# A change to a kernel

A Trainium2 kernel in Tile for eight cores. Each change is traced through the code before it is run; then its result is given, and at the end why.

## The inputs

From the reference program:

~~~python
kernel_name = 'mk_hybrid_d1_jaxref_r8_0cd0e3'
~~~

The reference program's inputs, by name, type and shape, before any split over the cores:

~~~text
L0_attn_a_x: bfloat16 [4, 512, 128]
L0_attn_a_proj_w: bfloat16 [2, 128, 512]
L0_attn_a_proj_b: bfloat16 [2, 512]
L0_attn_a_reto_w: bfloat16 [2, 128, 128]
L0_attn_a_reto_b: bfloat16 [2, 128]
L0_attn_a_ln1_g: bfloat16 [2, 128]
L0_attn_a_ln1_b: bfloat16 [2, 128]
L0_attn_a_ln2_g: bfloat16 [2, 128]
L0_attn_a_ln2_b: bfloat16 [2, 128]
L0_attn_a_ffn1_w: bfloat16 [2, 128, 512]
L0_attn_a_ffn1_b: bfloat16 [2, 512]
L0_attn_a_ffn2_w: bfloat16 [2, 512, 128]
L0_attn_a_ffn2_b: bfloat16 [2, 128]
L0_attn_a_lnf_g: bfloat16 [128]
L0_attn_a_lnf_b: bfloat16 [128]
L0_attn_b_Wq: bfloat16 [16, 128, 8]
L0_attn_b_Wk: bfloat16 [16, 128, 8]
L0_attn_b_Wv: bfloat16 [16, 128, 8]
L0_attn_b_Wo: bfloat16 [128, 128]
L0_attn_b_bo: bfloat16 [128]
L0_ffn_gate_w: bfloat16 [128, 8]
L0_ffn_w1: bfloat16 [8, 128, 512]
L0_ffn_w3: bfloat16 [8, 128, 512]
L0_ffn_w2: bfloat16 [8, 512, 128]
~~~

## The kernel

This version passes the check below. Lines that stand in the diff are not repeated here, as marked.

~~~python
from contextlib import ExitStack
import numpy as np
import ml_dtypes
from concourse import mybir
import concourse.bass as bass
AF = mybir.ActivationFunctionType
ALU = mybir.AluOpType
AX = mybir.AxisListType
F32 = mybir.dt.float32
BF = mybir.dt.bfloat16
HF = mybir.dt.float16
NEG = -1e30
EPS = 1e-5
def input_shard_spec():
    return {"L0_attn_a_x": (("core_a", "core_b"), None, None)}
def _tables():
    gamma = np.float32(1.0) - np.float32(2.0) ** (-5.0 - np.arange(16, dtype=np.float32))
    g = np.repeat(gamma.astype(np.float64), 8)
    hd = np.arange(128)
    r = np.arange(128)
    var = ((hd[:, None] % 32) // 8 == np.arange(4)[None, :]).astype(np.float64)
    block = (hd[:, None] // 8 == hd[None, :] // 8).astype(np.float64)
# ... lines 23 to 35 stand in the diff
        co = np.stack([one * half, g**256 if half == 0 else one, g**128, one * (1 - half)], 1)
        aug = np.zeros((128, 5))
        aug[9::32, 0] = -60000.0
        aug[10::32, 1] = -60000.0
        aug[8::32, 2:5] = 1.0
        aug[9::32, 3] = 60000.0 * (half == 0)
        aug[10::32, 4] = 60000.0 * (half == 1)
        pf.append(np.concatenate([co, aug], axis=1))
    return cb.astype(ml_dtypes.bfloat16), ch.astype(np.float16), np.stack(pf).astype(np.float32)
def kernel(tc, ins, outs):
    nc = tc.nc
    V, S, T, G, SP = nc.vector, nc.scalar, nc.tensor, nc.gpsimd, nc.sync
    out = outs[0]
    I = {k.replace("L0_attn_a_", "a_").replace("L0_attn_b_", "b_").replace("L0_ffn_", "f_"): v for k, v in ins.items()}
    cb_np, ch_np, pf_np = _tables()
    cb_d, ch_d, pf_d = nc.inline_tensor(cb_np, "cb"), nc.inline_tensor(ch_np, "ch"), nc.inline_tensor(pf_np, "pf")
    pid = nc.partition_id()
    half = pid % 2
    peer = (pid // 2) * 2 + (1 - half)
    groups = [list(range(8))]
    with (
        tc.sbuf_pool(name="const", bufs=1) as cp,
        tc.sbuf_pool(name="work", bufs=2) as wp,
    ):
        P = {}
        def pools(nbig, nsm, nacc):
            es = ExitStack()
            P["big"] = es.enter_context(tc.psum_pool(name="pbig", bufs=nbig))
# ... lines 64 to 69 stand in the diff
        def small(dt=F32, pool="sm"):
            return P[pool].tile([128, 512], dt, name="sm", tag=pool)
        def smallb():
# ... lines 73 to 79 stand in the diff
            return t
# ... lines 81 to 98 stand in the diff
        SP.dma_start(out=rows[:, 0:2, :], in_=I["a_reto_b"][:, :].unsqueeze(0).broadcast_to([128, 2, 128]))
        f1 = cp.tile([128, 2, 512], BF, name="f1")
        SP.dma_start(out=f1[:, 0, :], in_=I["a_ffn1_w"][0])
        fb = cp.tile([128, 2, 4], BF, name="fb")
        SP.dma_start(out=fb[:], in_=I["a_ffn1_b"][:, :].rearrange("l (p c) -> p l c", c=4))
        f2 = cp.tile([128, 2, 4, 128], BF, name="f2")
        SP.dma_start(out=f2[:, 0], in_=I["a_ffn2_w"][0].rearrange("(p c) d -> p c d", c=4))
        SP.dma_start(out=rows[:, 2:4, :], in_=I["a_ffn2_b"][:, :].unsqueeze(0).broadcast_to([128, 2, 128]))
        SP.dma_start(out=pw[:, 1, :], in_=I["a_proj_w"][1])
        SP.dma_start(out=f1[:, 1, :], in_=I["a_ffn1_w"][1])
        SP.dma_start(out=f2[:, 1], in_=I["a_ffn2_w"][1].rearrange("(p c) d -> p c d", c=4))
        SP.dma_start(out=rows[:, 4, :], in_=I["a_lnf_g"][:].unsqueeze(0).broadcast_to([128, 128]))
# ... lines 111 to 116 stand in the diff
        wqkv = cp.tile([128, 3, 16, 8], BF, name="wqkv")
        for k, nm in enumerate(("b_Wq", "b_Wk", "b_Wv")):
# ... lines 119 to 137 stand in the diff
        G.memset(mhalf[:], -0.5)
# ... lines 139 to 146 stand in the diff
            mv = wp.tile([128, n, 2], F32, name="mv" + tag, tag="mv")
            for t in range(n):
                V.bn_stats(st[:, t, :], x[:, t, :])
            for t in range(n):
                V.bn_aggr(mv[:, t, :], st[:, t, :])
            return mv
        def rsqrt(mv, n, tag, mul=None, add=EPS):
            ve = wp.tile([128, n], F32, name="ve" + tag, tag="ve")
            if mul is None:
                V.tensor_scalar(ve[:], mv, add, None, ALU.add)
            else:
                V.tensor_scalar(ve[:], mv, mul, add, ALU.mult, ALU.add)
            rs = wp.tile([128, n], F32, name="rs" + tag, tag="rs")
            G.tensor_tensor(rs[:], ve[:], mhalf[:, 0:n], ALU.pow)
            return rs
        def center(x, mv, rs, n, tag, fine=False):
            xc = wp.tile([128, n, 128], HF, name="xc" + tag, tag="xc%d" % n)
            dg = wp.tile([128, n, 128], HF, name="dg" + tag, tag="dg%d" % n)
            for t in range(n):
                V.tensor_scalar(xc[:, t, :], x[:, t, :], mv[:, t, 0:1], None, ALU.subtract)
            if fine:
                xl = wp.tile([128, n, 128], HF, name="xl" + tag, tag="xl%d" % n)
                for t in range(n):
                    V.scalar_tensor_tensor(xl[:, t, :], x[:, t, :], mv[:, t, 0:1], xc[:, t, :], ALU.subtract, ALU.subtract)
            p = small()
            for t in range(n):
                V.tensor_scalar(dg[:, t, :], ident, rs[:, t:t + 1], None, ALU.mult)
                T.matmul(p[:, t * 128:(t + 1) * 128], lhsT=xc[:, t, :], rhs=dg[:, t, :], start=True, stop=not fine)
                if fine:
                    T.matmul(p[:, t * 128:(t + 1) * 128], lhsT=xl[:, t, :], rhs=dg[:, t, :], start=False, stop=True)
            return p
        def ln_T(x, n, tag, fine=False):
            mv = stats(x, n, tag)
            return center(x, mv, rsqrt(mv[:, :, 1], n, tag), n, tag, fine)
        xr = cp.tile([128, 2, 128], F32, name="xr")
        ubuf = cp.tile([128, 2, 128], HF, name="ubuf")
        uall = cp.tile([128, 8, 256], HF, name="uall")
        def retention(l):
            nt = 4 if l == 0 else 2
# ... lines 186 to 303 stand in the diff
                inter(sR[:, 1], 2, 1)
# ... lines 305 to 310 stand in the diff
                inter(rB[:, 0], 2, 1)
                inter(rB[:, 1], 3, 1, True)
            gd = wp.tile([128, 256], HF, name="gd")
            po = small()
            for t in range(2):
                c = slice(t * 128, (t + 1) * 128)
                V.scalar_tensor_tensor(gd[:, c], ret[:, c], 0.5, gt[:, c], ALU.mult, ALU.mult)
                T.matmul(po[:, c], lhsT=gd[:, c], rhs=rw[:, l, :], start=True, stop=True)
# ... lines 319 to 340 stand in the diff
            V.tensor_tensor(xr[:], pf2[:, 0:256].rearrange("p (t c) -> p t c", t=2), xrb[:], ALU.add)
        with tc.manual_schedule(engines={ET.PE, ET.DVE, ET.Activation}):
# ... lines 343 to 362 stand in the diff
            xT = wp.tile([128, 256], HF, name="xTm")
            V.tensor_copy(xT[:], pt[:, 0:256])
            xTl = wp.tile([128, 256], HF, name="xTl")
            V.tensor_tensor(xTl[:], pt[:, 0:256], xT[:], ALU.subtract)
            pl = small()
            for t in range(2):
                T.matmul(pl[:, t * 8:(t + 1) * 8], lhsT=xT[:, t * 128:(t + 1) * 128], rhs=gwb[:], start=True, stop=False)
                T.matmul(pl[:, t * 8:(t + 1) * 8], lhsT=xTl[:, t * 128:(t + 1) * 128], rhs=gwb[:], start=False, stop=True)
            lg = wp.tile([128, 2, 8], F32, name="lg")
            V.tensor_copy(lg[:], pl[:, 0:16].rearrange("p (t e) -> p t e", t=2))
            mx = wp.tile([128, 2, 8], F32, name="mx")
            for t in range(2):
                V.max(out=mx[:, t, :], in_=lg[:, t, :])
            sm = wp.tile([128, 2], F32, name="smid")
            V.tensor_tensor(sm[:], mx[:, :, 0], mx[:, :, 1], ALU.add)
            df = wp.tile([128, 2, 8], F32, name="df")
            for t in range(2):
                V.tensor_scalar(df[:, t, :], lg[:, t, :], 2.0, sm[:, t:t + 1], ALU.mult, ALU.subtract)
            tg = wp.tile([128, 2, 8], F32, name="tg")
            S.activation(tg[:], df[:], AF.Tanh, scale=0.5)
            ge = wp.tile([128, 2, 8], F32, name="ge")
            for t in range(2):
                V.tensor_scalar(ge[:, t, :], lg[:, t, :], mx[:, t, 1:2], None, ALU.is_ge)
            gate = wp.tile([128, 2, 8], HF, name="gate")
            V.scalar_tensor_tensor(gate[:].rearrange("p t e -> p (t e)"), tg[:].rearrange("p t e -> p (t e)"), 1.0, ge[:].rearrange("p t e -> p (t e)"), ALU.add, ALU.mult)
            xg = wp.tile([128, 8, 256], HF, name="xg")
            acc = small()
            def gates(q):
                pg = big()
                for e4 in range(4):
                    e = 4 * q + e4
                    for t in range(2):
                        T.matmul(pg[:, e4 * 256 + t * 128: e4 * 256 + (t + 1) * 128], lhsT=gate[:, t, e:e + 1].broadcast_to([128, 128]), rhs=ident, start=True, stop=True)
                V.tensor_tensor(xg[:, 4 * q:4 * q + 4, :], pg[:].rearrange("p (e n) -> p e n", e=4), xT[:].unsqueeze(1).broadcast_to([128, 4, 256]), ALU.mult)
            def up(e, w, rhs):
                p = big()
                wv = w[:, e, :].rearrange("p (q c) -> p c q", c=4)
                for c in range(4):
                    T.matmul(p[:, c * 256:(c + 1) * 256], lhsT=wv[:, c, :], rhs=rhs, start=True, stop=True)
                return p
            sil = wp.tile([128, 8, 1024], HF, name="sil", bufs=1)
            hs = wp.tile([128, 8, 4, 256], HF, name="hs", bufs=1)
            def silu(e):
                a = up(e, w1, xT[:])
                S.activation(sil[:, e, :], a[:], AF.Silu)
            def down(e):
                for t in range(2):
                    for c in range(4):
                        T.matmul(acc[:, t * 128:(t + 1) * 128], lhsT=hs[:, e, c, t * 128:(t + 1) * 128], rhs=w2[:, e, c, :], start=(e == 0 and t == 0 and c == 0), stop=(e == 7 and c == 3), skip_group_check=True)
            silu(0)
            silu(1)
            gates(0)
            gates(1)
            for e in range(8):
                b = up(e, w3, xg[:, e, :])
                V.tensor_tensor(hs[:, e].rearrange("p c n -> p (c n)"), b[:], sil[:, e, :], ALU.mult)
                if e + 2 < 8:
                    silu(e + 2)
                if e > 0:
                    down(e - 1)
            down(7)
            xo = cp.tile([128, 2, 128], odt, name="xo" + nm)
# ... lines 425 to 438 stand in the diff
        pt = ln_T(x2, 2, "at")
        x2b = cp.tile([128, 2, 128], F32, name="x2b")
        G.tensor_tensor(x2b[:], x2[:], bo[:].unsqueeze(1).broadcast_to([128, 2, 128]), ALU.add)
        xTo = cp.tile([128, 2, 128], HF, name="xTo")
        V.tensor_copy(xTo[:], pt[:, 0:256].rearrange("p (t n) -> p t n", t=2))
        xall = cp.tile([128, 8, 256], HF, name="xall")
        with tc.collective(replica_groups=groups, shared_outs=[xall[:]], sems=1, stream="x") as cc:
            (recv,) = cc.sems
            n = cc.remote_dma_broadcast_einops(xall[:], xTo[:].rearrange("p t n -> p (t n)"), remote_sem=recv, repeat="R p f -> S p R f")
            cc.wait_inc(recv, n, acquire=[xall[:]])
        es.close()
        es = pools(2, 3, 1)
        xTp = cp.tile([128, 2, 128], HF, name="xTp")
# ... lines 452 to 458 stand in the diff
            p = big()
            for i in range(4):
                T.matmul(p[:, i * 256:(i + 1) * 256], lhsT=wx[:, w, i], rhs=src[:], start=True, stop=True)
            return p[:].rearrange("p (i t n) -> p i t n", i=4, t=2)
# ... lines 463 to 470 stand in the diff
        rc = wp.tile([128, 256], F32, name="rc")
        ao = wp.tile([128, 256], HF, name="ao")
        pTs = {}
        p1t = {}
        def p1mm(g, jp):
            t, il = grp[g]
            nb = 2 + 2 * t
# ... lines 478 to 484 stand in the diff
                    j = 2 * jp + jj
                    o = jj * 512 + ii * W
                    ops.append(lambda o=o, j=j, i=i, ii=ii: T.matmul(ps[:, o:o + W], lhsT=qx[32 * j:32 * j + 32, i, t, :], rhs=kx[32 * j:32 * j + 32, i, 0:nb, :], start=(ii == 0), stop=False, skip_group_check=True))
            def fin():
                for jj in range(2):
                    for ii in range(len(il)):
                        o = jj * 512 + (ii + 1) * W
                        T.matmul(ps[:, o - 256:o - 128], lhsT=identb, rhs=mN, start=False, stop=True, skip_group_check=True)
                V.tensor_reduce(nmx[:, t, il[0]:il[-1] + 1, 64 * jp + 8:64 * jp + 64:32].rearrange("p i j -> p j i"), ps[:].rearrange("p (j i n) -> p j i n", j=2, n=W), AX.X, ALU.max, negate=True)
            return ops, fin
        def q2(g):
            t, il = grp[g]
            pq = p1t[g]
            for ii, i in enumerate(il):
                T.matmul(pq[:, ii * 128:(ii + 1) * 128], lhsT=wx[:, 0, i], rhs=xTo[:, t, :], start=True, stop=False)
                T.matmul(pq[:, ii * 128:(ii + 1) * 128], lhsT=nmx[:, t, i, :], rhs=ident, start=False, stop=True)
            S.activation(qx2[:, il[0]:il[-1] + 1, t, :], pq[:, 0:128 * len(il)].rearrange("p (i n) -> p i n", n=128), AF.Identity, bias=aug(t))
        def p2mm(g, jp):
            t, il = grp[g]
            nb = 2 + 2 * t
            W = nb * 128
            if g not in pTs:
                pTs[g] = wp.tile([128, 4, len(il), W], HF, name="pT%d" % t, tag="pT", bufs=3)
            pT = pTs[g]
            if g >= 4:
                ps = big()
                pss = [ps[:, 0:512], ps[:, 512:1024]]
            else:
                pss = [small() for _ in range(2)]
            ops = []
            for ii, i in enumerate(il):
                for b in range(nb):
                    for jj in range(2):
                        j = 2 * jp + jj
                        o = ii * W + b * 128
                        ops.append(lambda o=o, j=j, i=i, b=b, ii=ii, jj=jj: T.matmul(pss[jj][:, o:o + 128], lhsT=kx[32 * j:32 * j + 32, i, b, :], rhs=qx2[32 * j:32 * j + 32, i, t, :], start=(ii == 0 and b == 0), stop=False, skip_group_check=True))
            def fin():
                for jj in range(2):
                    for ii in range(len(il)):
                        o = (ii + 1) * W
                        T.matmul(pss[jj][:, o - 256:o - 128], lhsT=identb, rhs=mT, start=False, stop=True, skip_group_check=True)
                    if g < 4:
                        S.activation(pT[:, 2 * jp + jj], pss[jj][:].rearrange("p (i n) -> p i n", n=W), AF.Exp, scale=float(1.0 / np.sqrt(8.0)))
                if g >= 4:
                    S.activation(pT[:, 2 * jp:2 * jp + 2], ps[:].rearrange("p (j i n) -> p j i n", j=2, n=W), AF.Exp, scale=float(1.0 / np.sqrt(8.0)))
            return ops, fin
        def both(a, b):
            (o1, f1_), (o2, f2_) = a, b
            n = max(len(o1), len(o2)) // 2
            for k in range(n):
                for o in (o1, o2):
                    for f in o[2 * k:2 * k + 2]:
                        f()
            f2_()
            f1_()
        def one(a):
            for f in a[0]:
                f()
            a[1]()
        def av(g, part):
            t, il = grp[g]
            pT = pTs[g]
            nb = 2 + 2 * t
            order = [b for b in range(nb) if b != nb - 2] + [nb - 2]
# ... lines 549 to 555 stand in the diff
        def norm(t):
            c = slice(t * 128, (t + 1) * 128)
# ... lines 558 to 564 stand in the diff
            S.activation(kx[:, :, 0::2, :], pk, AF.Identity, bias=aug(2))
            V.tensor_copy(xTp[:].rearrange("p t n -> p (t n)"), xall[:, bass.ds(peer, 1), :].rearrange("p o f -> p (o f)"))
            V.tensor_scalar(qx[:, :, 1, :], p[:, :, 1, :], aug(1), None, ALU.add)
            vproj(xTo, 0, V.tensor_copy)
# ... lines 569 to 575 stand in the diff
            one(p1mm(1, 0))
            q2(0)
            one(p1mm(1, 1))
            nd = small(pool="acc")
            for g in range(6):
                if g < 4:
                    both(p2mm(g, 0), p1mm(g + 2, 1))
                else:
                    one(p2mm(g, 0))
                if g < 5:
                    q2(g + 1)
                if g > 0:
                    av(g - 1, 0)
                if g < 4:
                    both(p2mm(g, 1), p1mm(g + 2, 0))
                else:
                    one(p2mm(g, 1))
                if g > 0:
                    av(g - 1, 1)
                if g == 2:
                    norm(0)
            av(5, 0)
            av(5, 1)
            norm(1)
        po = small()
        for t in range(2):
            T.matmul(po[:, t * 128:(t + 1) * 128], lhsT=ao[:, t * 128:(t + 1) * 128], rhs=woT[:], start=True, stop=True)
# ... lines 603 to 609 stand in the diff
            (recv,) = cc.sems
            n = cc.remote_dma_broadcast_einops(oall[:], x4[:].rearrange("p t n -> p (t n)"), remote_sem=recv, repeat="R p f -> S p R f")
            cc.wait_inc(recv, n, acquire=[oall[:]])
        ov = oall[:].rearrange("p (b h) (t d) -> p b h t d", h=2, t=2)
        od = out[:, :, :].rearrange("b (c p) d -> p b c d", p=128)
        for h in range(2):
            SP.dma_start(out=od[:, :, h, :], in_=ov[:, :, h, 0, :])
            S.dma_start(out=od[:, :, 3 - h, :], in_=ov[:, :, h, 1, :])
        es.close()
~~~

## The check

Each version is built for the chip and then run in the instruction-level simulator with its race detector on. The run must end, and the outputs must be finite and agree with the reference within bounds. A version can fail by a data race, a semaphore race, a deadlock, NaN or inf, wrong values, a read of memory that it has not written, or a refusal by the build. The simulator fills memory that was never written with NaN and refuses most reads of bytes that still belong to an earlier tile. Tile gives a tile its slot at its first write; tiles of one tag take their slots in the order in which the code first writes them, while other ready work may be reordered; a deadlock over slots is found when the kernel is built.

## Change 1, to the kernel above

~~~diff
--- before.py
+++ after.py
@@ -23,13 +23,12 @@
     ident = np.eye(128)
     tri = (r[None, :] >= r[:, None]).astype(np.float64)
     onesexp = np.broadcast_to((np.arange(32)[None, :] // 8 == np.arange(4)[:, None]).astype(np.float64).reshape(1, 128), (128, 128))
-    wvmask = np.broadcast_to(var.T.reshape(1, 512), (128, 512))
     causal_n = np.where(r[None, :] <= r[:, None], 0.0, NEG)
-    cb = np.concatenate([ident, tri, block, onesexp, wvmask, causal_n, causal_n.T], axis=1)
+    cb = np.concatenate([onesexp, ident, causal_n, causal_n.T], axis=1)
     tq = g[:, None] ** r[None, :]
     tk = (g[:, None] ** -r[None, :].astype(float))[:, None, :] * var[:, :, None]
     tkl = g[None, :] ** (128.0 - r[:, None])
-    ch = np.concatenate([ident, tq, tk.reshape(128, 512), tkl], axis=1)
+    ch = np.concatenate([ident, tq, tk.reshape(128, 512), tkl, tri, block], axis=1)
     pf = []
     for half in (0, 1):
         one = np.ones(128)
@@ -64,6 +63,8 @@
             P["sm"] = es.enter_context(tc.psum_pool(name="psm", bufs=nsm))
             if nacc:
                 P["acc"] = es.enter_context(tc.psum_pool(name="pacc", bufs=nacc))
+            else:
+                P["fp"] = es.enter_context(tc.psum_pool(name="pfill", bufs=1)).tile([128, 512], F32, name="fillp")
             return es
         def big():
             return P["big"].tile([128, 1024], F32, name="big", tag="big")
@@ -73,7 +74,7 @@
             return small(BF)
         def smallh():
             return small(HF)
-        es = pools(2, 4, 0)
+        es = pools(2, 3, 0)
         def load(shape, dt, src, name, eng=SP):
             t = cp.tile(shape, dt, name=name)
             eng.dma_start(out=t[:], in_=src)
@@ -81,18 +82,19 @@
         S.preload_act_table(AF.Gelu)
         x0 = cp.tile([128, 4, 128], BF, name="x0")
         xd = I["a_x"][0]
-        offs = (half, 1 - half, 3 - half, half + 2)
-        for s in (0, 2, 1, 3):
-            SP.dma_start(out=x0[:, s, :], in_=xd[bass.ds(offs[s] * 128, 128), :])
-        ch = load(list(ch_np.shape), HF, ch_d[:, :], "cht", S)
+        pa = S.partition_id() % 2
+        for eng, s, off in ((SP, 0, half), (SP, 2, 3 - half), (S, 1, 1 - pa), (S, 3, pa + 2)):
+            eng.dma_start(out=x0[:, s, :], in_=xd[bass.ds(off * 128, 128), :])
+        ch = load(list(ch_np.shape), HF, ch_d[:, :], "cht")
         vec = cp.tile([16, 128], BF, name="vec")
-        for k, nm in enumerate(("a_ln1_g", "a_ln1_b", "a_ln2_g", "a_ln2_b")):
-            S.dma_start(out=vec[2 * k:2 * k + 2, :], in_=I[nm][:, :])
+        S.dma_start(out=vec[0:2, :], in_=I["a_ln1_g"][:, :])
+        S.dma_start(out=vec[2:4, :], in_=I["a_ln1_b"][:, :])
         S.dma_start(out=vec[8:16, :], in_=I["a_proj_b"][:, :].rearrange("l (c d) -> (l c) d", c=4))
         pw = cp.tile([128, 2, 512], BF, name="pw")
         SP.dma_start(out=pw[:, 0, :], in_=I["a_proj_w"][0])
         brow = load([1, 2, 512], BF, I["a_proj_b"][:, :].unsqueeze(0), "brow", S)
-        cb = load(list(cb_np.shape), BF, cb_d[:, :], "cbt", S)
+        S.dma_start(out=vec[4:6, :], in_=I["a_ln2_g"][:, :])
+        S.dma_start(out=vec[6:8, :], in_=I["a_ln2_b"][:, :])
         pf = load([128, pf_np.shape[2]], F32, pf_d[bass.ds(half, 1), :, :].rearrange("o p f -> p (o f)"), "pft")
         rw = load([128, 2, 128], BF, I["a_reto_w"][:, :, :].rearrange("l d f -> d l f"), "rw")
         rows = cp.tile([128, 6, 128], BF, name="rows")
@@ -111,6 +113,7 @@
         SP.dma_start(out=rows[:, 5, :], in_=I["a_lnf_b"][:].unsqueeze(0).broadcast_to([128, 128]))
         lnf = rows[:, 4:6, :]
         gwb = load([128, 8], BF, I["f_gate_w"][:, :], "gwb")
+        cb = load(list(cb_np.shape), BF, cb_d[:, :], "cbt")
         w1 = load([128, 8, 512], BF, I["f_w1"][:, :, :].rearrange("e d f -> d e f"), "w1")
         w3 = load([128, 8, 512], BF, I["f_w3"][:, :, :].rearrange("e d f -> d e f"), "w3")
         w2 = load([128, 8, 4, 128], BF, I["f_w2"][:, :, :].rearrange("e (p c) d -> p e c d", c=4), "w2")
@@ -119,19 +122,19 @@
             SP.dma_start(out=wqkv[:, k, :, :], in_=I[nm][:, :, :].rearrange("h d k -> d h k"))
         wo = load([128, 128], BF, I["b_Wo"][:, :], "wo")
         bo = load([128, 128], BF, I["b_bo"][:].unsqueeze(0).broadcast_to([128, 128]), "bo")
-        identb, tri, block = cb[:, 0:128], cb[:, 128:256], cb[:, 256:384]
-        onesexp = cb[:, 384:512].rearrange("p (i c) -> p i c", i=4)
-        wvmask = cb[:, 512:1024].rearrange("p (i c) -> p i c", i=4)
-        mN, mT = cb[:, 1024:1152], cb[:, 1152:1280]
+        onesexp = cb[:, 0:128].rearrange("p (i c) -> p i c", i=4)
+        identb, mN, mT = cb[:, 128:256], cb[:, 256:384], cb[:, 384:512]
         ident, tq = ch[:, 0:128], ch[:, 128:256]
         tk = ch[:, 256:768].rearrange("p (i n) -> p i n", i=4)
-        tkl = ch[:, 768:896]
+        tkl, tri, block = ch[:, 768:896], ch[:, 896:1024], ch[:, 1024:1152]
         co = lambda c: pf[:, c:c + 1]
         aug = lambda c: pf[:, 4 + c:5 + c]
         def fill(n):
-            p = small()
             for _ in range(n):
-                T.matmul(p[:, 0:256], lhsT=identb, rhs=cb[:, 0:256], start=True, stop=True)
+                T.matmul(P["fp"][:, 0:256], lhsT=ident, rhs=ch[:, 0:256], start=True, stop=True)
+        def table(func, dep):
+            tt = wp.tile([128, 1], F32, name="tbl", tag="tbl")
+            S.activation(tt[:], dep, func, scale=0.0)
         ones = cp.tile([1, 128], HF, name="ones")
         G.memset(ones[:], 1.0)
         mhalf = cp.tile([128, 4], F32, name="mhalf")
@@ -139,8 +142,14 @@
         vT = cp.tile([128, 16], F32, name="vT")
         hb = cp.tile([128, 2], F32, name="hb")
         b1 = cp.tile([128, 2, 4], F32, name="b1")
-        wvx = cp.tile([128, 3, 4, 128], BF, name="wvx")
-        bvx = cp.tile([1, 2, 4, 128], BF, name="bvx")
+        vxr = cp.tile([128, 2, 2, 544], HF, name="vxr")
+        G.memset(vxr[:], 0.0)
+        vxa = cp.tile([128, 4, 544], HF, name="vxa")
+        G.memset(vxa[:], 0.0)
+        def diag(v):
+            return v.rearrange("p (i x) -> p i x", x=136)[:, :, 0:128].rearrange("p i (j c) -> p i j c", c=32)[:, :, :, 0:8]
+        def heads(v):
+            return v.rearrange("p (j i d) -> p i j d", i=4, d=8)
         ET = mybir.EngineType
         def stats(x, n, tag):
             st = wp.tile([128, n, 6], F32, name="st" + tag, tag="st")
@@ -186,118 +195,127 @@
             own = [0, 2] if l == 0 else [0, 1]
             if l == 0:
                 mv = stats(x0, 4, "0")
-                pt = center(x0, mv, rsqrt(mv[:, :, 1], 4, "00", 1.0 + EPS, EPS * EPS), 4, "0")
-                vt = smallb()
-                T.transpose(vt[:, 0:16], vec[:], identb[0:16, 0:16])
+                rs00 = rsqrt(mv[:, :, 1], 4, "00", 1.0 + EPS, EPS * EPS)
+                vt = small()
+                T.matmul(vt[:, 0:16], lhsT=vec[:], rhs=ident[0:16, 0:16], start=True, stop=True)
                 V.tensor_copy(vT[:], vt[:, 0:16])
+                V.tensor_scalar(hb[:], vT[:, 8:16].rearrange("p (l c) -> p l c", l=2)[:, :, 3], 0.5, None, ALU.mult)
+                pt = center(x0, mv, rs00, 4, "0")
             else:
+                fill(14)
                 pt = ln_T(xr, 2, "a1")
             xT = wp.tile([128, nt, 128], HF, name="xT%d" % l)
-            V.tensor_scalar(xT[:], pt[:, 0:nt * 128].rearrange("p (t n) -> p t n", t=nt), vT[:, l:l + 1], vT[:, 2 + l:3 + l], ALU.mult, ALU.add)
             if l == 0:
-                V.tensor_scalar(hb[:], vT[:, 8:16].rearrange("p (l c) -> p l c", l=2)[:, :, 3], 0.5, None, ALU.mult)
                 rs = rsqrt(mv[:, 0::2, 1], 2, "01")
+                pv4 = pt[:].rearrange("p (t n) -> p t n", t=4)
+                V.tensor_scalar(xT[:, 0::2, :], pv4[:, 0::2, :], vT[:, l:l + 1], vT[:, 2 + l:3 + l], ALU.mult, ALU.add)
+                S.activation(xT[:, 1::2, :], pv4[:, 1::2, :], AF.Identity, bias=vT[:, 2 + l:3 + l], scale=vT[:, l:l + 1])
+            else:
+                V.tensor_scalar(xT[:, 0, :], pt[:, 0:128], vT[:, l:l + 1], vT[:, 2 + l:3 + l], ALU.mult, ALU.add)
+                S.activation(xT[:, 1, :], pt[:, 128:256], AF.Identity, bias=vT[:, 2 + l:3 + l], scale=vT[:, l:l + 1])
             xo_ap = xT[:, 0::2, :] if l == 0 else xT[:]
             pbias = lambda c: vT[:, 8 + 4 * l + c:9 + 4 * l + c]
             kvs = [0, 1, 3] if l == 0 else [0, 1]
             kn = wp.tile([128, 3, 128], HF, name="kn")
             vn = wp.tile([128, 3, 128], HF, name="vn")
-            qk = big()
+            qk = small()
+            vx = vxr[:, l]
             def kvrow(u, t):
                 pk = small()
                 T.matmul(pk[:, 0:256], lhsT=xT[:, t, :], rhs=pw[:, l, 128:384], start=True, stop=False)
                 T.matmul(pk[:, 0:256], lhsT=ones[:], rhs=brow[:, l, 128:384], start=False, stop=True)
                 V.tensor_tensor(kn[:, u, :], pk[:, 0:128], tkl, ALU.mult)
                 S.copy(vn[:, u, :], pk[:, 128:256])
+                if t in own:
+                    S.copy(diag(vx[:, own.index(t)]), heads(pk[:, 128:256]))
             def states():
                 pu = small()
                 n = len(kvs)
                 for u in range(n):
                     T.matmul(pu[:, u * 128:(u + 1) * 128], lhsT=kn[:, u, :], rhs=vn[:, u, :], start=True, stop=True)
                 return pu
-            if l == 1:
+            T.matmul(qk[:, 256:512], lhsT=pw[:, l, 128:256], rhs=xo_ap, start=True, stop=True)
+            T.matmul(qk[:, 0:256], lhsT=pw[:, l, 0:128], rhs=xo_ap, start=True, stop=True)
+            kx = wp.tile([128, 4, 2, 128], HF, name="kx")
+            qT = wp.tile([128, 2, 128], HF, name="qT")
+            scT = wp.tile([128, 2, 4, 4, 128], HF, name="scT")
+            def kxe(t):
+                V.scalar_tensor_tensor(kx[:, :, t, :], qk[:, 256 + t * 128:384 + t * 128].unsqueeze(1).broadcast_to([128, 4, 128]), pbias(1), tk, ALU.add, ALU.mult)
+            def scores(t):
+                ps = [big(), big()]
+                for i in range(4):
+                    for j in range(4):
+                        T.matmul(ps[j // 2][:, j % 2 * 512 + i * 128: j % 2 * 512 + (i + 1) * 128], lhsT=kx[32 * j:32 * j + 32, i, t, :], rhs=qT[32 * j:32 * j + 32, t, :], start=True, stop=True)
+                d = [scT[:, t, 2 * jp:2 * jp + 2].rearrange("p j i n -> p (j i) n") for jp in range(2)]
+                src = [p[:].rearrange("p (a n) -> p a n", n=128) for p in ps]
+                V.tensor_tensor(d[0], src[0], tri.unsqueeze(1).broadcast_to([128, 8, 128]), ALU.mult)
+                S.copy(d[1], src[1])
+                G.affine_select(out=d[1], in_=d[1], pattern=[[0, 8], [1, 128]], compare_op=ALU.is_ge, fill=0.0, base=0, channel_multiplier=-1)
+            def qeva():
+                V.scalar_tensor_tensor(qT[:], qk[:, 0:256].rearrange("p (t n) -> p t n", t=2), pbias(0), tq.unsqueeze(1).broadcast_to([128, 2, 128]), ALU.add, ALU.mult)
+            qs = wp.tile([128, 4, 128], HF, name="qs")
+            xob = wp.tile([128, 256], HF, name="xob")
+            th = wp.tile([128, 256], HF, name="th")
+            gt = wp.tile([128, 256], HF, name="gt")
+            xrb = wp.tile([128, 2, 128], F32, name="xrb", tag="xrb")
+            def gate():
+                pxo = small()
+                T.matmul(pxo[:, 0:256], lhsT=pw[:, l, 384:512], rhs=xo_ap, start=True, stop=True)
+                S.activation(xob[:], pxo[:, 0:256], AF.Identity, bias=pbias(3))
+                S.activation(th[:], pxo[:, 0:256], AF.Tanh, bias=hb[:, l:l + 1], scale=0.5)
+            def scaled():
+                for c in range(4):
+                    S.activation(qs[:, c, :], qT[:, min(c, 1), :], AF.Copy, scale=co(c))
+            if l == 0:
+                kxe(0)
+                qeva()
+                kvrow(0, 0)
+                kxe(1)
+                scores(0)
+                kvrow(1, 1)
+                kvrow(2, 3)
+                pu = states()
+                sR = wp.tile([128, 3, 128], HF, name="sR")
+                pk2 = small()
+                T.matmul(pk2[:, 0:128], lhsT=xT[:, 2, :], rhs=pw[:, l, 256:384], start=True, stop=False)
+                T.matmul(pk2[:, 0:128], lhsT=ones[:], rhs=brow[:, l, 256:384], start=False, stop=True)
+                S.copy(diag(vx[:, 1]), heads(pk2[:, 0:128]))
+                V.tensor_tensor(sR[:], pu[:, 0:384].rearrange("p (t c) -> p t c", t=3), block.unsqueeze(1).broadcast_to([128, 3, 128]), ALU.mult)
+                scores(1)
+                gate()
+                scaled()
+                for t in range(2):
+                    G.tensor_scalar(xr[:, t, :], x0[:, 2 * t, :], mv[:, 2 * t, 0:1], rs[:, t:t + 1], ALU.subtract, ALU.mult)
+            else:
                 kvrow(0, 0)
                 kvrow(1, 1)
-            T.matmul(qk[:, 512:768], lhsT=pw[:, l, 128:256], rhs=xo_ap, start=True, stop=True)
-            T.matmul(qk[:, 0:256], lhsT=pw[:, l, 0:128], rhs=xo_ap, start=True, stop=True)
-            if l == 1:
+                kxe(0)
+                qeva()
                 pu = states()
-            kx = wp.tile([128, 4, 2, 128], HF, name="kx")
-            qT = wp.tile([128, 2, 128], HF, name="qT")
-            def kxe(t):
-                V.scalar_tensor_tensor(kx[:, :, t, :], qk[:, 512 + t * 128:640 + t * 128].unsqueeze(1).broadcast_to([128, 4, 128]), pbias(1), tk, ALU.add, ALU.mult)
-            kxe(0)
-            V.scalar_tensor_tensor(qT[:], qk[:, 0:256].rearrange("p (t n) -> p t n", t=2), pbias(0), tq.unsqueeze(1).broadcast_to([128, 2, 128]), ALU.add, ALU.mult)
-            if l == 1:
                 V.tensor_tensor(ubuf[:], pu[:, 0:256].rearrange("p (t c) -> p t c", t=2), block.unsqueeze(1).broadcast_to([128, 2, 128]), ALU.mult)
                 with tc.collective(replica_groups=groups, shared_outs=[uall[:]], sems=1, stream="u") as cc:
                     (recv,) = cc.sems
                     n = cc.remote_dma_broadcast_einops(uall[:], ubuf[:].rearrange("p t c -> p (t c)"), remote_sem=recv, repeat="R p f -> S p R f")
                     cc.wait_inc(recv, n, acquire=[uall[:]])
-            kxe(1)
-            qs = wp.tile([128, 4, 128], HF, name="qs")
-            for c in range(4):
-                G.tensor_scalar(qs[:, c, :], qT[:, min(c, 1), :], co(c), None, ALU.mult)
-            vx = wp.tile([128, 2, 4, 128], HF, name="vx")
-            def vxp(t):
-                pv = small()
-                T.matmul(pv[:], lhsT=xT[:, own[t], :], rhs=wvx[:, l], start=True, stop=False)
-                T.matmul(pv[:], lhsT=ones[:], rhs=bvx[:, l], start=False, stop=True)
-                S.copy(vx[:, t], pv[:].rearrange("p (i c) -> p i c", i=4))
-            scT = wp.tile([128, 2, 4, 4, 128], HF, name="scT")
-            def scores(t, jp):
-                ps = big()
-                for i in range(4):
-                    for jj in range(2):
-                        j = 2 * jp + jj
-                        T.matmul(ps[:, jj * 512 + i * 128: jj * 512 + (i + 1) * 128], lhsT=kx[32 * j:32 * j + 32, i, t, :], rhs=qT[32 * j:32 * j + 32, t, :], start=True, stop=True)
-                d = scT[:, t, 2 * jp:2 * jp + 2].rearrange("p j i n -> p (j i) n")
-                src = ps[:].rearrange("p (a n) -> p a n", n=128)
-                if jp == 0:
-                    V.tensor_tensor(d, src, tri.unsqueeze(1).broadcast_to([128, 8, 128]), ALU.mult)
-                else:
-                    S.copy(d, src)
-                    G.affine_select(out=d, in_=d, pattern=[[0, 8], [1, 128]], compare_op=ALU.is_ge, fill=0.0, base=0, channel_multiplier=-1)
-            if l == 0:
-                for q in range(2):
-                    V.tensor_tensor(wvx[:, q], pw[:, q, 256:384].unsqueeze(1).broadcast_to([128, 4, 128]), wvmask, ALU.mult) if q == 0 else None
-                    G.tensor_tensor(bvx[:, q], brow[:, q, 256:384].unsqueeze(1).broadcast_to([1, 4, 128]), wvmask[0:1], ALU.mult)
-            scores(0, 1)
-            scores(0, 0)
-            vxp(0)
-            scores(1, 1)
-            scores(1, 0)
-            pxo = small()
-            T.matmul(pxo[:, 0:256], lhsT=pw[:, l, 384:512], rhs=xo_ap, start=True, stop=True)
-            if l == 0:
-                for u, t in enumerate(kvs):
-                    kvrow(u, t)
-                pu = states()
-                sR = wp.tile([128, 3, 128], HF, name="sR")
-                V.tensor_tensor(sR[:], pu[:, 0:384].rearrange("p (t c) -> p t c", t=3), block.unsqueeze(1).broadcast_to([128, 3, 128]), ALU.mult)
-            vxp(1)
-            xob = wp.tile([128, 256], HF, name="xob")
-            S.activation(xob[:], pxo[:, 0:256], AF.Identity, bias=pbias(3))
-            th = wp.tile([128, 256], HF, name="th")
-            S.activation(th[:], pxo[:, 0:256], AF.Tanh, bias=hb[:, l:l + 1], scale=0.5)
-            if l == 0:
-                for t in range(2):
-                    V.tensor_scalar(xr[:, t, :], x0[:, 2 * t, :], mv[:, 2 * t, 0:1], rs[:, t:t + 1], ALU.subtract, ALU.mult)
-            xrb = wp.tile([128, 2, 128], F32, name="xrb", tag="xrb")
+                scores(0)
+                kxe(1)
+                fill(4)
+                scores(1)
+                gate()
+                scaled()
             G.tensor_tensor(xrb[:], xr[:], rows[:, l:l + 1, :].broadcast_to([128, 2, 128]), ALU.add)
-            gt = wp.tile([128, 256], HF, name="gt")
             V.scalar_tensor_tensor(gt[:], th[:], 1.0, xob[:], ALU.add, ALU.mult)
             ret = small()
-            def av(t, jp):
+            def av(t):
                 for i in range(4):
-                    for j in (2 * jp, 2 * jp + 1):
-                        T.matmul(ret[32 * j:32 * j + 32, t * 128:(t + 1) * 128], lhsT=vx[:, t, i, 32 * j:32 * j + 32], rhs=scT[:, t, j, i, :], start=(t == 0 and i == 0), stop=False, skip_group_check=True, tile_position=(0, 32 * j))
+                    for j in range(4):
+                        T.matmul(ret[32 * j:32 * j + 32, t * 128:(t + 1) * 128], lhsT=vx[:, t, 128 * i + 32 * j:128 * i + 32 * j + 32], rhs=scT[:, t, j, i, :], start=(t == 0 and i == 0), stop=False, skip_group_check=True, tile_position=(0, 32 * j))
             def inter(R, c, t, stop=False):
                 T.matmul(ret[:, t * 128:(t + 1) * 128], lhsT=R, rhs=qs[:, c, :], start=False, stop=stop, skip_group_check=True)
-            av(0, 0)
-            av(0, 1)
-            av(1, 0)
-            av(1, 1)
+            fill(4)
+            av(0)
+            fill(2)
+            av(1)
             if l == 0:
                 inter(sR[:, 1], 0, 0)
                 inter(sR[:, 0], 1, 1)
@@ -305,6 +323,7 @@
                 inter(sR[:, 2], 3, 1, True)
             else:
                 rB = wp.tile([128, 2, 128], HF, name="rB")
+                fill(2)
                 V.tensor_copy(rB[:].rearrange("p t c -> p (t c)"), uall[:, bass.ds(peer, 1), :].rearrange("p o f -> p (o f)"))
                 inter(ubuf[:, 0], 1, 1)
                 inter(rB[:, 0], 0, 0)
@@ -319,22 +338,23 @@
             V.tensor_tensor(xr[:], po[:, 0:256].rearrange("p (t c) -> p t c", t=2), xrb[:], ALU.add)
         def ffn(l):
             xrb = wp.tile([128, 2, 128], F32, name="xrb", tag="xrb")
+            fill(14)
             if l == 0:
                 V.tensor_copy(b1[:], fb[:])
             pt = ln_T(xr, 2, "f%d" % l)
             G.tensor_tensor(xrb[:], xr[:], rows[:, 2 + l:3 + l, :].broadcast_to([128, 2, 128]), ALU.add)
             xT2 = wp.tile([128, 256], HF, name="xT2")
-            V.tensor_scalar(xT2[:], pt[:, 0:256], vT[:, 4 + l:5 + l], vT[:, 6 + l:7 + l], ALU.mult, ALU.add)
-            if l == 0:
-                V.tensor_tensor(wvx[:, 1], pw[:, 1, 256:384].unsqueeze(1).broadcast_to([128, 4, 128]), wvmask, ALU.mult)
+            V.tensor_scalar(xT2[:, 0:128], pt[:, 0:128], vT[:, 4 + l:5 + l], vT[:, 6 + l:7 + l], ALU.mult, ALU.add)
+            S.activation(xT2[:, 128:256], pt[:, 128:256], AF.Identity, bias=vT[:, 6 + l:7 + l], scale=vT[:, 4 + l:5 + l])
             hh = wp.tile([128, 4, 256], HF, name="hh")
             f1v = f1[:, l, :].rearrange("p (q c) -> p c q", c=4)
-            ph = [big(), big()]
+            ph = [big(), big(), small(), small()]
             for c in range(4):
-                d = ph[c % 2][:, (c // 2) * 512:(c // 2) * 512 + 256]
+                d = ph[c][:, 0:256]
                 T.matmul(d, lhsT=f1v[:, c, :], rhs=xT2[:], start=True, stop=True)
                 S.activation(hh[:, c, :], d, AF.Gelu, bias=b1[:, l, c:c + 1])
             pf2 = small()
+            fill(3)
             for c in range(4):
                 for t in range(2):
                     T.matmul(pf2[:, t * 128:(t + 1) * 128], lhsT=hh[:, c, t * 128:(t + 1) * 128], rhs=f2[:, l, c, :], start=(c == 0 and t == 0), stop=(c == 3), skip_group_check=True)
@@ -343,20 +363,19 @@
             for l in range(2):
                 retention(l)
                 ffn(l)
-        def normalize(x, mv, rs, n, dt, tag):
-            xh = wp.tile([128, n, 128], dt, name="xh" + tag, tag="xh" + str(dt))
-            for t in range(n):
-                V.tensor_scalar(xh[:, t, :], x[:, t, :], mv[:, t, 0:1], rs[:, t:t + 1], ALU.subtract, ALU.mult)
-            return xh
         es.close()
-        es = pools(3, 2, 0)
+        es = pools(2, 3, 0)
+        x0b = cp.tile([128, 2, 128], F32, name="x0b")
+        G.tensor_tensor(x0b[:], x0[:, 0::2, :], lnf[:, 1:2, :].broadcast_to([128, 2, 128]), ALU.add)
+        x1 = cp.tile([128, 2, 128], F32, name="x1")
+        fill(14)
         mv = stats(xr, 2, "lf")
         rs = rsqrt(mv[:, :, 1], 2, "lf")
-        xhf = normalize(xr, mv, rs, 2, F32, "lf")
-        x1 = cp.tile([128, 2, 128], F32, name="x1")
-        V.tensor_tensor(xhf[:], xhf[:], lnf[:, 0:1, :].broadcast_to([128, 2, 128]), ALU.mult)
-        V.tensor_tensor(xhf[:], xhf[:], lnf[:, 1:2, :].broadcast_to([128, 2, 128]), ALU.add)
-        V.tensor_tensor(x1[:], xhf[:], x0[:, 0::2, :], ALU.add)
+        xhf = wp.tile([128, 2, 128], F32, name="xhf")
+        for t in range(2):
+            V.scalar_tensor_tensor(xhf[:, t, :], xr[:, t, :], mv[:, t, 0:1], lnf[:, 0, :], ALU.subtract, ALU.mult)
+        for t in range(2):
+            V.scalar_tensor_tensor(x1[:, t, :], xhf[:, t, :], rs[:, t:t + 1], x0b[:, t, :], ALU.mult, ALU.add)
         def moe(x, odt, nm):
             fill(14)
             pt = ln_T(x, 2, nm, True)
@@ -425,14 +444,13 @@
             V.scalar_tensor_tensor(xo[:].rearrange("p t c -> p (t c)"), acc[:, 0:256], 0.5, x[:].rearrange("p t c -> p (t c)"), ALU.mult, ALU.add)
             return xo
         x2 = moe(x1, F32, "m0")
-        V.tensor_tensor(wvx[:, 2], wqkv[:, 2].rearrange("p h k -> p (h k)").unsqueeze(1).broadcast_to([128, 4, 128]), wvmask, ALU.mult)
         wx = cp.tile([128, 2, 4, 128], BF, name="wx")
         G.memset(wx[:], 0.0)
         for k in range(2):
             for i in range(4):
                 G.tensor_copy(wx[:, k, i].rearrange("p (j c) -> p j c", j=4)[:, :, 0:8], wqkv[:, k].rearrange("p (j i) d -> p i j d", i=4)[:, i])
-        pwo = smallb()
-        T.transpose(pwo[:, 0:128], wo[:], identb)
+        pwo = small()
+        T.matmul(pwo[:, 0:128], lhsT=wo[:], rhs=ident, start=True, stop=True)
         woT = cp.tile([128, 128], BF, name="woT")
         V.tensor_copy(woT[:], pwo[:, 0:128])
         fill(14)
@@ -452,7 +470,6 @@
         qx = cp.tile([128, 4, 2, 128], HF, name="qx")
         qx2 = cp.tile([128, 4, 2, 128], HF, name="qx2")
         kx = cp.tile([128, 4, 4, 128], HF, name="kxb")
-        vx = cp.tile([128, 4, 4, 128], HF, name="vxb")
         nmx = cp.tile([128, 2, 4, 128], HF, name="nmx")
         V.memset(nmx[:], 0.0)
         def proj(w, src):
@@ -463,8 +480,8 @@
         def vproj(src, o, cp_):
             for t in range(2):
                 pv = small()
-                T.matmul(pv[:], lhsT=src[:, t, :], rhs=wvx[:, 2], start=True, stop=True)
-                cp_(vx[:, 2 * t + o], pv[:].rearrange("p (i c) -> p i c", i=4))
+                T.matmul(pv[:, 0:128], lhsT=src[:, t, :], rhs=wqkv[:, 2].rearrange("p h k -> p (h k)"), start=True, stop=True)
+                cp_(diag(vxa[:, 2 * t + o]), heads(pv[:, 0:128]))
         nd = None
         first = [True] * 4
         grp = [(0, (0, 1)), (0, (2, 3))] + [(1, (i,)) for i in range(4)]
@@ -478,7 +495,7 @@
             W = nb * 128
             ps = big()
             p1t[g] = ps
-            T.matmul(ps[:, 0:256], lhsT=identb, rhs=cb[:, 0:256], start=True, stop=True, skip_group_check=True)
+            T.matmul(ps[:, 0:256], lhsT=identb, rhs=cb[:, 128:384], start=True, stop=True, skip_group_check=True)
             ops = []
             for ii, i in enumerate(il):
                 for jj in range(2):
@@ -549,7 +566,7 @@
             for b in order[part * nb // 2:(part + 1) * nb // 2]:
                 for ii, i in enumerate(il):
                     for j in range(4):
-                        T.matmul(nd[32 * j:32 * j + 32, t * 128:(t + 1) * 128], lhsT=vx[:, b, i, 32 * j:32 * j + 32], rhs=pT[:, j, ii, b * 128:(b + 1) * 128], start=first[j], stop=False, skip_group_check=True, tile_position=(0, 32 * j))
+                        T.matmul(nd[32 * j:32 * j + 32, t * 128:(t + 1) * 128], lhsT=vxa[:, b, 128 * i + 32 * j:128 * i + 32 * j + 32], rhs=pT[:, j, ii, b * 128:(b + 1) * 128], start=first[j], stop=False, skip_group_check=True, tile_position=(0, 32 * j))
                         first[j] = False
                     for j in range(4):
                         T.matmul(nd[32 * j:32 * j + 32, 256 + t * 128:256 + (t + 1) * 128], lhsT=onesexp[:, i, :], rhs=pT[:, j, ii, b * 128:(b + 1) * 128], start=False, stop=(t == 1 and i == 3 and b == order[-1]), skip_group_check=True, tile_position=(0, 32 * j))
@@ -558,7 +575,7 @@
             V.reciprocal(rc[:, c], nd[:, 256 + t * 128:384 + t * 128])
             V.tensor_tensor(ao[:, c], nd[:, c], rc[:, c], ALU.mult)
         with tc.manual_schedule(engines={ET.PE, ET.DVE, ET.Activation}):
-            S.preload_act_table(AF.Exp)
+            table(AF.Exp, xTo[:, 0, 0:1])
             p = proj(0, xTo)
             V.tensor_scalar(qx[:, :, 0, :], p[:, :, 0, :], aug(0), None, ALU.add)
             pk = proj(1, xTo)
@@ -569,7 +586,6 @@
             p = proj(1, xTp)
             S.activation(kx[:, :, 1, :], p[:, :, 0, :], AF.Identity, bias=aug(3))
             S.activation(kx[:, :, 3, :], p[:, :, 1, :], AF.Identity, bias=aug(4))
-            fill(3)
             one(p1mm(0, 0))
             one(p1mm(0, 1))
             vproj(xTp, 1, S.copy)
@@ -603,7 +619,7 @@
         x3 = cp.tile([128, 2, 128], F32, name="x3")
         V.tensor_tensor(x3[:], po[:, 0:256].rearrange("p (t c) -> p t c", t=2), x2b[:], ALU.add)
         es.close()
-        es = pools(3, 2, 0)
+        es = pools(2, 3, 0)
         x4 = moe(x3, BF, "m1")
         oall = cp.tile([128, 8, 256], BF, name="oall")
         with tc.collective(replica_groups=groups, shared_outs=[oall[:]], sems=1, stream="o") as cc:
~~~

### Trace

1. The hunks in order:
   - `_tables`: `cb` becomes onesexp, ident, causal_n, causal_n.T (512 columns); `ch` gains tri and block (1152 columns).
   - `pools`: a one-bank `pfill` tile `P["fp"]` where `nacc` is 0; the first call becomes `pools(2, 3, 0)`.
   - Loads: `x0` on two queues with `pa`; `vec` split differently; `cb` loaded later.
   - Views re-indexed; `fill` writes `P["fp"]`; `table` is new; `vxr`, `vxa`, `diag`, `heads` replace `wvx`, `bvx`.
   - `retention`: `qk` becomes a small tile, `scores` takes two big tiles, and order and engines change.
   - `ffn`: `ph` uses two big and two small tiles; `xT2` is split over DVE and ACT.
   - Final norm: `normalize` removed, `x0b` added; pools `(3,2,0)` become `(2,3,0)`.
   - Attention: `vproj`, `av` and the warm-up operand change; `preload_act_table(AF.Exp)` becomes `table`; `fill(3)` is removed.

2. Constants. In `cb`, onesexp is 0:128, ident 128:256, causal_n 256:384, its transpose 384:512, as the views say. In `ch`, the widths 128+128+512+128 put tri at 896:1024 and block at 1024:1152, also as sliced. The p1 warm-up reads `cb[:, 128:384]`, so -1e30 enters `ps[:, 0:256]`. Does it survive? The first op at o=0 has `start=(ii == 0)` and W is 256 or 512, so it covers columns 0:256 and overwrites. No trace of it remains.

3. PSUM banks. `(2,3,0)` takes 2*2 + 3 + 1 = 8; `(2,3,1)` takes 4 + 3 + 1 = 8 without fp. Each phase fits exactly in eight.

4. Is `P["fp"]` used after its pool closed? During attention the entry is stale. The printed `fill(3)` there is removed. `fill(14)` before `ln_T(x2, 2, "at")` stands ahead of `es.close()`. The last `pools(2, 3, 0)` rebinds fp before `moe(x3...)`. No visible fill meets the stale tile. The fill reads `ch[:, 0:256]`, ident and tq, both finite.

5. `x0` offsets. The old tuple was half, 1-half, 3-half, half+2 for s=0..3. The new pairs are s=0 half, s=2 3-half, s=1 1-pa, s=3 pa+2, with `pa` the same parity read on ACT. All four slots are written. Whether `S.partition_id()` exists as an engine method cannot be seen from the lines; it stays a small risk.

6. `vec`. Rows 0:2, 2:4, 4:6, 6:8, 8:16 are all written, in the old places. `lhsT=vec[:]` with a 16x16 identity gives [128,16] in F32, the same transpose. The mix of BF and HF operands already occurs in `T.matmul(pk..., lhsT=xT, rhs=pw)`, and neither operand is fp32.

7. `diag`. 544 = 4*136, so element (i,j,d) sits at 136i + 32j + d = 128i + 32j + (8i + d). The reader takes `128 * i + 32 * j` for 32 columns, so it sees v at offset 8i+d, which is where `var` had its ones: (hd%32)//8 == i. The largest address is 408+96+7 = 511. `heads` reads hd = 32j+8i+d. For i=0, j=0 this is 0..7 into 0..7; for i=2, j=1, hd 48..55 goes to 304..311, which block 256+32 holds at offset 16. The remaining columns come from `G.memset(vxr[:], 0.0)` and the like for `vxa`, and Tile orders these with the copies and matmuls.

8. Are all vx slots filled? For l=0, `own` is [0,2]: `kvrow(0, 0)` writes slot 0, tiles 1 and 3 are not in `own`, and `pk2` from `xT[:, 2, :]` with the brow v bias writes slot 1. For l=1 both `kvrow` calls write. In attention `vproj` covers 2t+o for o=0,1, that is 0..3. The weights `wqkv[:, 2]` flatten to h*8+k with h=4j+i, matching `heads`. No slot is missed.

9. Small slots, three, under manual order. For l=0 the first writes are vt, pt, qk, pk0, pk1, pk3, pu, pk2, pxo, ret, po. `pk0` takes the place of vt or pt, both read before `kvrow`. `qk` lives until `kxe(1)`, issued on DVE right after kn 0 and before the score multiply. Every later tile waits only on reads already issued earlier on DVE or ACT. For l=1: pt, qk, pk0, pk1, pu. With qk held until `kxe(1)`, pk1 needs pt freed, which the two `xT` reads do; pu needs pk0 freed, which kn, vn and the diag copy do. None of these reads depends on pu. `kxe(1)` follows the DVE part of `scores(0)`, which needs `kxe(0)`, `qeva` and both big slots (step 10). No cycle.

10. Big slots. `scores(0)` takes both; `scores(1)` waits for one DVE multiply and one ACT copy issued earlier. PE between them does `kvrow`, `states` and `pk2`, whose consumers are also in order. In `moe`, two big tiles rotate: `silu(0)`, `silu(1)`, gates, then b and a alternating. b is freed by a multiply needing only `sil[:, e]`, written earlier. No cycle. In `ffn` the fourth small, `pf2`, needs pt freed, which happens when `xT2` is made, before the first hidden matmul runs.

11. PSUM collisions. The Trainium skill's PSUM page says two engines on one bank and quadrant collide, reads included. `xT` and `xT2` are now read from one pt by DVE and ACT. Tile tracks same-bank pairs of two engines within a tensor and serializes them, so this closes. For row tiles j=0..3, `ps[j // 2]` at `j % 2 * 512` gives each j its own bank, so two row tiles never share one.

12. Accumulation. `ret` starts at t=0, i=0 for each j, each in its own 32-partition quadrant; t=1 writes other columns with cleared bits, then `inter` adds. The skill's per-quadrant clearing keeps one j from harming another. The two `qk` groups each use one matmul, so the second start destroys no sum.

13. Values. `qk` k half is at 256:512 and `kxe(t)` reads 256+128t. `qs` on ACT scales qT by `co(c)`: the same product. `AF.Copy` with a pointer scale is a question for the builder; the ScalarE pages give scale as an immediate or a [128,1] pointer and mention Copy only for special operand handling, so a refusal is not shown. `x1` is ((x-mean)*gain)*rs + (x0+bias), algebraically the old one. `xr` on GpSimd touches SBUF only. `mv` and `rs` have two slots: the next rs after "01" takes the slot of "00".

14. `table` computes exp(0*x), reads written `xTo`, and writes a tile nobody reads. The ScalarE page says the back end places a load before each activation that needs one, so removing the preload costs no correctness. Removed names `wvx`, `bvx`, `wvmask` and `normalize` have no remaining printed use.

15. SBUF. `vxr` and `vxa` add 4352 bytes each, x0b 1024, ch 512; removed are wvx 3072, bvx 2048, the two work vx slots 4096, vxb 4096 and 1536 of cb. The sum shrinks.

16. Weighing: no failure was found. The riskiest new access is the skewed `diag` write against the 128-stride read, closed by 136i = 128i + 8i and the memsets. The remaining doubts are the ACT `partition_id` and the Copy scale, both build matters. A pass is expected.

Verdict before the run: it passes the check (chance of passing: 82 in 100).

### Result

The version passed the check.

## Why change 1 passed

A near version deadlocked:

~~~text
concourse.bass_interp.DeadlockException: Deadlock detected!
Tile big_513 (needed by I-516, InstMatmult from kernel.py::248) is waiting for a slot of tag 'big' (without tag= or offset=, a tile's tag is its name) of pool 'pbig' (bufs=2); all of that tag's slots are held by big_478, big_512.
If the tiles on a line above must be live at the same time, raise bufs= for their tag or give some of them another tag.
Core 0, ins I-517, InstMatmult from kernel.py::248 deadlocked waiting for instruction I-516, InstMatmult from kernel.py::248 to start in instruction I-517
[cut]
~~~

From that version to this one:

~~~diff
--- before.py
+++ after.py
@@ -219,5 +219,5 @@
             kn = wp.tile([128, 3, 128], HF, name="kn")
             vn = wp.tile([128, 3, 128], HF, name="vn")
-            qk = big()
+            qk = small()
             vx = vxr[:, l]
             def kvrow(u, t):
@@ -235,5 +235,5 @@
                     T.matmul(pu[:, u * 128:(u + 1) * 128], lhsT=kn[:, u, :], rhs=vn[:, u, :], start=True, stop=True)
                 return pu
-            T.matmul(qk[:, 512:768], lhsT=pw[:, l, 128:256], rhs=xo_ap, start=True, stop=True)
+            T.matmul(qk[:, 256:512], lhsT=pw[:, l, 128:256], rhs=xo_ap, start=True, stop=True)
             T.matmul(qk[:, 0:256], lhsT=pw[:, l, 0:128], rhs=xo_ap, start=True, stop=True)
             kx = wp.tile([128, 4, 2, 128], HF, name="kx")
@@ -241,5 +241,5 @@
             scT = wp.tile([128, 2, 4, 4, 128], HF, name="scT")
             def kxe(t):
-                V.scalar_tensor_tensor(kx[:, :, t, :], qk[:, 512 + t * 128:640 + t * 128].unsqueeze(1).broadcast_to([128, 4, 128]), pbias(1), tk, ALU.add, ALU.mult)
+                V.scalar_tensor_tensor(kx[:, :, t, :], qk[:, 256 + t * 128:384 + t * 128].unsqueeze(1).broadcast_to([128, 4, 128]), pbias(1), tk, ALU.add, ALU.mult)
             def scores(t):
                 ps = [big(), big()]
~~~

The tightest place is `scores` in `retention(1)`. Its `ps = [big(), big()]` takes both slots of a tag with `bufs=2`, while `qk` still awaits its last read, `kxe(1)`, which is written after `scores(0)`. The line that keeps this right is `qk = small()`.

In the near version `qk = big()` held one slot and `ps[0]` took the other. With i=0, the matmuls for j=0 and 1 write `ps[0]`, and j=2 needs `ps[1]`, so PE stops there. The i=1 to 3 matmuls that complete `ps[0]` queue behind it. On DVE, under `tc.manual_schedule`, the multiply by `tri` waits for all of `ps[0]`, and `kxe(1)` waits behind that multiply, so `qk` never frees its slot.

The message names tag 'big' of 'pbig' (bufs=2), `big_513` waiting and `big_478`, `big_512` holding. These fit `ps[1]`, `qk` and `ps[0]`: moving `qk` to a small tile is all that the repair changes, and it passed. In `retention(0)`, `kxe(1)` precedes `scores(0)`, so no such cycle arises there.

As a small tile, `qk` fits one bank: k in columns 256:512 and q in 0:256. Of the three small slots it holds one; `pk1` follows the reads of `pt`, and `pu` follows those of `pk0`.

The deciding rule is the code's slot count with in-order engine queues. The message shows the held slots and the stopped PE matmuls; the DVE wait follows from the code.

On a chip. No chip run of this version is shown, and a pass in the simulator leaves that open.

The trace in hindsight. The forecast was right. No step's conclusion is false; the word "only" in step 13 is too strong, since the ScalarE page also lists copy among the cheap functions of every table set. Step 9 decided it: it places `kxe(1)` behind the DVE part of `scores(0)` in layer 1 and finds that nothing before it waits for the small slot that `qk` holds. Step 10 adds that `scores(0)` takes both big slots; it does not spell out that a third big tile alive there would close a cycle, which the near version shows. Steps 3, 7 and 15 recount correctly: 8 banks, top address 511, and 10240 bytes added against 14848 removed, leaving aside the tiny `tbl` tile. The pass settles the two open doubts, `S.partition_id()` in step 5 and `AF.Copy` with a pointer scale in step 13, for the build and the simulator only.

To carry over. When a helper takes every slot of a tag at once under a manual schedule, list each tile of that tag still awaiting a read, and check whether that read is queued behind the helper's own consumer.
